# A change to a kernel

A Trainium2 kernel in Tile for eight cores. Each change is traced through the code before it is run; then its result is given, and at the end why.

## The inputs

From the reference program:

~~~python
kernel_name = 'mk_adaln_ffn_d1_seqx_r4_71960d'
~~~

The reference program's inputs, by name, type and shape, before any split over the cores:

~~~text
x: bfloat16 [64, 64, 1024]
cond_128: bfloat16 [64, 128]
fside_S_0: bfloat16 [64]
L0_cond_weight: bfloat16 [64, 16, 9]
L0_cond_c_weight: bfloat16 [64, 128]
L0_ffn_W: bfloat16 [1024, 1024]
L0_ffn_b: bfloat16 [1024]
L0_ffn_A: bfloat16 [8, 1024, 16]
L0_ffn_B: bfloat16 [8, 16, 1024]
L0_ffn_p_scores: bfloat16 [8]
~~~

## The kernel

This version passes the check below.

~~~python
from concourse import bass, mybir
from concourse.libnrt import (
    PhysicalAddress,
    get_dma_mask_from_physical,
    logical_to_physical_core_id,
)
F32 = mybir.dt.float32
BF16 = mybir.dt.bfloat16
ACT = mybir.ActivationFunctionType
ALU = mybir.AluOpType
P = 128
NB = 8
NT = 4
NP = 8
D = 1024
HALF = D // 2
QUART = D // 4
PH = ((0, 1), (2, 3, 4), (5, 6, 7))
PAIR = (0, 3, 2, 1)
L = NT - 1
PIECES = [
    (r, n, c, w)
    for c, n, w in ((0, 64, QUART), (QUART, 64, QUART), (HALF, 32, HALF))
    for r in range(0, P, n)
]
PIECES_H = (
    [(a, 0, 64, c, QUART) for c in (0, QUART) for a in range(2)],
    [(a, r, 32, 0, HALF) for a in range(2) for r in (0, 32)],
)
def input_shard_spec():
    return {
        "x": (("core_a", "core_b", "hbm"), None, None),
        "L0_ffn_W": (("core_a", "core_b", "hbm"), None),
        "L0_ffn_A": (("core_a", "core_b", "hbm"), None, None),
        "cond_128": (("core_a", "core_b", "hbm"), None),
    }
def kernel(tc, ins, outs):
    nc = tc.nc
    x, cond = ins["x"], ins["cond_128"]
    bias, cw, ccw = ins["fside_S_0"], ins["L0_cond_weight"], ins["L0_cond_c_weight"]
    W, bf, A, Bm, ps = (ins["L0_ffn_" + k] for k in ("W", "b", "A", "B", "p_scores"))
    x, cond, bias, cw, ccw, W, bf, A, Bm, ps = (
        h[tuple(slice(None) for _ in h.shape)] for h in (x, cond, bias, cw, ccw, W, bf, A, Bm, ps)
    )
    out_rows = outs[0][:, :, :].rearrange("n c l -> (n c) l").rearrange("(r t p) j -> t p r j", r=8, t=NT)
    with (
        tc.tile_pool(name="const", bufs=1) as cp,
        tc.tile_pool(name="work", bufs=2) as wp,
        tc.psum_pool(name="psb", bufs=1) as pb,
        tc.psum_pool(name="pss", bufs=2) as psm,
        tc.manual_schedule(),
    ):
        recv = [cp.tile([P, 7, D], BF16, name=f"recv{t}") for t in range(L)]
        recv_h = cp.tile([P, 2, 7, HALF], BF16, name="recv_h")
        K = [[pb.tile([P, 512], F32, name=f"K{i}{j}", tag=f"K{i}{j}") for j in range(2)] for i in range(3)]
        w_mine = cp.tile([P, D], BF16, name="w_mine")
        nc.sync.dma_start(out=w_mine[:], in_=W)
        w_nat = cp.tile([64, 16, 9], BF16, name="w_nat")
        nc.scalar.dma_start(out=w_nat[:], in_=cw)
        cols = [len(ph) * P + (0 if k else NP * 16) for k, ph in enumerate(PH)]
        mine = [cp.tile([P, n], BF16, name=f"mine{k}") for k, n in enumerate(cols)]
        wT = [cp.tile([P, 8, n], BF16, name=f"wT{k}") for k, n in enumerate(cols)]
        warm = cp.tile([P, 512], BF16, name="warm")
        nc.vector.memset(warm[:], 0.0)
        act_warm = cp.tile([1, 8], F32, name="act_warm")
        nc.vector.memset(act_warm[:], 1.0)
        nc.scalar.activation(act_warm[:], act_warm[:], ACT.Sqrt)
        ident = cp.tile([P, P], BF16, name="ident")
        nc.gpsimd.memset(ident[:], 0.0)
        nc.gpsimd.affine_select(
            out=ident[:], in_=ident[:], compare_op=ALU.not_equal, fill=1.0,
            base=0, pattern=[[-1, P]], channel_multiplier=1,
        )
        mask = cp.tile([64, 4], BF16, name="mask")
        nc.gpsimd.memset(mask[:], 1.0)
        nc.gpsimd.affine_select(
            out=mask[:], in_=mask[:], compare_op=ALU.is_ge, fill=0.0,
            base=0, pattern=[[-16, 4]], channel_multiplier=1,
        )
        nc.gpsimd.affine_select(
            out=mask[:], in_=mask[:], compare_op=ALU.is_ge, fill=0.0,
            base=15, pattern=[[16, 4]], channel_multiplier=-1,
        )
        with tc.collective(
            replica_groups=[list(range(8))], shared_outs=[w[:] for w in wT] + [r[:] for r in recv] + [recv_h[:]], sems=8 * NT + 2 + len(PH)
        ) as cc:
            bias_sb = cp.tile([1, 64], BF16, name="bias_sb")
            nc.gpsimd.dma_start(out=bias_sb[:], in_=bias.unsqueeze(0))
            pair = cp.tile([P, 2, 2, 64], F32, name="pair")
            x_pad = [cp.tile([P, D + 8], BF16, name=f"x{t}") for t in range(L)]
            ones = cp.tile([P, P], BF16, name="ones")
            nc.gpsimd.memset(ones[:], 1.0)
            odd, even, low = (cp.tile([P, 1], F32, name=k) for k in ("odd", "even", "low"))
            nc.vector.tensor_reduce(out=odd[:], in_=ident[:, 1::2], axis=mybir.AxisListType.X, op=ALU.add)
            nc.vector.tensor_reduce(out=even[:], in_=ident[:, 0::2], axis=mybir.AxisListType.X, op=ALU.add)
            trim = cp.tile([P, 2, 4], BF16, name="trim")
            for d, keep in enumerate((odd, even)):
                nc.vector.tensor_copy(out=trim[:, d], in_=keep[:].to_broadcast([P, 4]))
            pick = cp.tile([P, 8], BF16, name="pick")
            with nc.allow_low_precision("one term of the sum is not zero"):
                nc.vector.tensor_reduce(
                    out=pick[:], in_=ident[:].rearrange("p (a n) -> p n a", n=8),
                    axis=mybir.AxisListType.X, op=ALU.add,
                )
            nc.vector.tensor_reduce(
                out=low[:], in_=ident[:].rearrange("p (a h n) -> p a h n", h=2, n=8)[:, :, 1],
                axis=mybir.AxisListType.XY, op=ALU.add,
            )
            nc.vector.tensor_scalar(out=low[:], in0=low[:], scalar1=-1.0, scalar2=None, op0=ALU.mult)
            V_two = cp.tile([P, 15, 16], BF16, name="V_two")
            nc.gpsimd.memset(V_two[:], 0.0)
            x_two = [None, None] + [cp.tile([P, 2, D], BF16, name=f"xx{t}") for t in range(2, NT)]
            for t in range(2):
                nc.gpsimd.memset(x_pad[t][:, 0:4], 0.0)
                nc.gpsimd.memset(x_pad[t][:, D + 4 : D + 8], 0.0)
            def load_x(t, eng=nc.sync):
                eng.dma_start(
                    out=x_pad[t][:, 4 : D + 4],
                    in_=x[2 * PAIR[t] : 2 * PAIR[t] + 2].rearrange("n c l -> (n c) l"),
                )
            def load_two(t):
                for n2 in range(2):
                    row = (2 * PAIR[t] + n2) * 64 * D
                    nc.gpsimd.dma_start(
                        out=x_two[t][:, n2],
                        in_=bass.AP(x.tensor, x.offset + row - 4, [[D, 64], [8, 2], [1, D]]),
                    )
            def trim_two(t):
                ends = x_two[t][:].rearrange("p n (b l) -> p n b l", l=4)[:, :, 0 :: D // 4 - 1]
                nc.gpsimd.tensor_tensor(
                    out=ends, in0=ends, in1=trim[:].unsqueeze(1).to_broadcast([P, 2, 2, 4]), op=ALU.mult
                )
            a_nat = cp.tile([P, NP, 16], BF16, name="a_nat")
            nc.sync.dma_start(out=a_nat[:], in_=A.rearrange("e (b p) r -> b (e p) r", p=NP))
            load_x(0)
            cond_sb = cp.tile([NB, 128], BF16, name="cond_sb")
            nc.sync.dma_start(out=cond_sb[:], in_=cond)
            ccw_sb = cp.tile([64, 128], BF16, name="ccw_sb")
            nc.sync.dma_start(out=ccw_sb[:], in_=ccw)
            load_x(1)
            ps_sb = cp.tile([P, 1], BF16, name="ps_sb")
            nc.sync.dma_start(out=ps_sb[:], in_=ps.unsqueeze(1).to_broadcast([8, 16]).unsqueeze(2))
            b_sb = cp.tile([P, D], BF16, name="b_sb")
            nc.sync.dma_start(out=b_sb[:], in_=Bm.rearrange("e r o -> (e r) o"))
            bf_bc = cp.tile([P, D], BF16, name="bf_bc")
            def load_bias(eng, cs):
                eng.dma_start(
                    out=bf_bc[:, cs], in_=bf[cs].unsqueeze(0).to_broadcast([P, cs.stop - cs.start])
                )
            load_bias(nc.sync, slice(0, QUART))
            x_h = cp.tile([P, 2, HALF], BF16, name="x_h")
            bf_h = cp.tile([P, HALF], BF16, name="bf_h")
            def load_late():
                load_bias(nc.gpsimd, slice(QUART, D))
                load_two(2)
                load_x(2, nc.gpsimd)
                load_two(L)
            def dummy(n, cols=512):
                for _ in range(n):
                    nc.tensor.matmul(
                        K[0][0][:, 0:cols], lhsT=warm[:, 0:P], rhs=warm[:, 0:cols], start=True, stop=True
                    )
            dummy(5)
            dummy(1, 128)
            E = cp.tile([64, 9, 4, 16], BF16, name="E")
            def build_e(eng, k0, k1):
                n = k1 - k0
                eng.tensor_tensor(
                    out=E[:, k0:k1],
                    in0=w_nat[:, :, k0:k1].rearrange("o c k -> o k c").unsqueeze(2).to_broadcast([64, n, 4, 16]),
                    in1=mask[:].unsqueeze(1).unsqueeze(3).to_broadcast([64, n, 4, 16]),
                    op=ALU.mult,
                )
            build_e(nc.vector, 0, 4)
            def share_w():
                w_ps = [psm.tile([P, n, P], BF16, name="w_ps", tag="sm") for n in (2, 6)]
                for p in range(NP):
                    nc.tensor.transpose(w_ps[p > 1][:, p - 2 * (p > 1)], w_mine[:, p::8], ident[:])
                for k, ph in enumerate(PH):
                    p0 = ph[0] - 2 * (k > 0)
                    nc.scalar.copy(
                        out=mine[k][:, 0 : len(ph) * P],
                        in_=w_ps[k > 0][:, p0 : p0 + len(ph)].rearrange("b p j -> b (p j)"),
                    )
                nc.gpsimd.tensor_copy(out=mine[0][:, 2 * P :], in_=a_nat[:].rearrange("b p r -> b (p r)"))
                for k in range(len(PH)):
                    sem = cc.sems[8 * NT + 2 + k]
                    inc = cc.remote_dma_broadcast_einops(
                        wT[k][:], mine[k][:], remote_sem=sem, repeat="R p f -> S p R f"
                    )
                    cc.wait_inc(sem, inc, acquire=[wT[k][:]])
                load_late()
            a_sb = cp.tile([P, NP, 8, 16], BF16, name="a_sb")
            def copy_a():
                nc.vector.tensor_copy(
                    out=a_sb[:],
                    in_=wT[0][:, :, 2 * P :].rearrange("b e (p r) -> b p e r", p=NP),
                )
            def w_cols(p, c0, cn):
                k = max(k for k in range(len(PH)) if PH[k][0] <= p)
                q = (p - PH[k][0]) * P
                return wT[k][:, c0 // P : (c0 + cn) // P, q : q + P]
            share_w()
            sent = [[] for _ in range(8)]
            cT = cp.tile([P, 16, 8], BF16, name="cT")
            cw_T = cp.tile([P, 64], BF16, name="cw_T")
            hi = cp.tile([P, 64], BF16, name="hi")
            ctx = cp.tile([P, 64], BF16, name="ctx")
            def small():
                return psm.tile([P, 512], F32, name="zc", tag="sm")
            def ctx_t():
                c_ps = psm.tile([P, 72], BF16, name="c_ps", tag="sm")
                nc.tensor.transpose(c_ps[:, 0:8], cond_sb[:], ident[0:8, 0:8])
                nc.tensor.transpose(c_ps[:, 8:72], ccw_sb[:], ident[0:64, 0:64])
                nc.scalar.copy(out=cT[:], in_=c_ps[:, 0:8].unsqueeze(1).to_broadcast([P, 16, 8]))
                nc.scalar.copy(out=cw_T[:], in_=c_ps[:, 8:72])
            def ctx_m():
                ctx_ps = small()[:, 0:64]
                nc.tensor.matmul(
                    ctx_ps, lhsT=cT[:].rearrange("k a n -> k (a n)"), rhs=cw_T[:],
                    start=True, stop=False, skip_group_check=True,
                )
                nc.tensor.matmul(
                    ctx_ps, lhsT=ones[0:1, :], rhs=bias_sb[:], start=False, stop=True, skip_group_check=True,
                )
                nc.scalar.copy(out=hi[:], in_=ctx_ps)
                nc.vector.scalar_tensor_tensor(
                    out=ctx[:], in0=hi[:], scalar=low[:], in1=ctx_ps, op0=ALU.mult, op1=ALU.add,
                )
            build_e(nc.vector, 4, 9)
            v_ps = psm.tile([P, 9, 64], BF16, name="v_ps", tag="sm")
            V = cp.tile([P, 9, 64], BF16, name="V")
            for r in range(9):
                for a in range(2):
                    nc.tensor.transpose(
                        v_ps[64 * a : 64 * a + 64, 8 - r, :], E[:, r].rearrange("o g c -> o (g c)"),
                        ident[0:64, 0:64], tile_position=(0, 64 * a),
                    )
            dummy(1)
            ctx_t()
            nc.vector.tensor_copy(out=V[:], in_=v_ps[:])
            ps_f = cp.tile([P, 1], F32, name="ps_f")
            V_one = cp.tile([P, 9, 16], BF16, name="V_one")
            with nc.allow_low_precision("one term of the sum is not zero"):
                nc.vector.tensor_reduce(
                    out=V_one[:], in_=V[:].rearrange("p k (g o) -> p k o g", g=4),
                    axis=mybir.AxisListType.X, op=ALU.add,
                )
            for d in range(2):
                nc.sync.dma_start(
                    out=V_two[d::2, 7 * d : 7 * d + 8], in_=V_one[64 * d : 64 * d + 64, 1 - d : 9 - d]
                )
            def load_h():
                for h in range(2):
                    nc.gpsimd.dma_start(
                        out=x_h[:, h], in_=x[2 * PAIR[L] + h].rearrange("c (a l) -> a c l", a=2)
                    )
            yT = [cp.tile([P, NP, P], BF16, name=f"yT{t}") for t in range(NT)]
            order = [7] + [i for i in range(16) if i not in (7, 8)] + [8]
            def conv_mm(t, cps, mid=lambda: None):
                for i, s in enumerate(order):
                    if i == 6:
                        mid()
                    p0, p1 = max(0, s - 8), min(7, s)
                    r0, npz = 8 - s + p0, p1 - p0 + 1
                    for q in range(4):
                        n2, h = q // 2, q % 2
                        rows = slice(32 * q, 32 * q + 32)
                        nc.tensor.matmul(
                            cps[n2][h][:, p0 * 32 : (p1 + 1) * 32],
                            lhsT=x_pad[t][rows, s : s + 8 * 127 + 1 : 8],
                            rhs=V[rows, r0 : r0 + npz, h * 32 : h * 32 + 32],
                            start=i == 0, stop=False, tile_position=(32 * q, 0),
                            skip_group_check=True,
                        )
                for q in range(4):
                    n2, h = q // 2, q % 2
                    rows = slice(32 * q, 32 * q + 16)
                    n = 2 * PAIR[t] + n2
                    nc.tensor.matmul(
                        cps[n2][h][:, 0:256], lhsT=pick[rows, n : n + 1].to_broadcast([16, P]),
                        rhs=ctx[rows, h * 32 : h * 32 + 32].unsqueeze(1).to_broadcast([16, NP, 32]),
                        start=False, stop=True, tile_position=(32 * q, 0), skip_group_check=True,
                    )
            def two_mm(t, n2, banks, off):
                for s in range(9):
                    for g in range(4):
                        last = s == NP
                        rows = slice(32 * g, 32 * g + (16 if last else 32))
                        n = 2 * PAIR[t] + n2
                        nc.tensor.matmul(
                            banks[g][:, off : off + P],
                            lhsT=pick[rows, n : n + 1].to_broadcast([16, P]) if last else x_two[t][rows, n2, s : s + 8 * 127 + 1 : 8],
                            rhs=ctx[rows, 16 * g : 16 * g + 16]
                            .unsqueeze(1).to_broadcast([16, NP, 16]) if last else V_two[rows, 7 - s : 15 - s],
                            start=s == 0, stop=last, tile_position=(32 * g, 0), skip_group_check=True,
                        )
            def two_evac(t, n2, nn, banks, off, on_act):
                for g in range(4):
                    eng = nc.scalar.copy if g in on_act else nc.vector.tensor_copy
                    eng(
                        out=yT[t][:].rearrange("b p (n g o) -> b n p g o", n=2, g=4)[:, n2 : n2 + nn, :, g],
                        in_=banks[g][:, off : off + P * nn].rearrange("b (n p o) -> b n p o", n=nn, p=NP),
                    )
            def conv_evac(t, cps, on_act=(0, 1)):
                for q in range(4):
                    n2, h = q // 2, q % 2
                    o = n2 * 64 + h * 32
                    eng = nc.scalar.copy if q in on_act else nc.vector.tensor_copy
                    eng(
                        out=yT[t][:, :, o : o + 32],
                        in_=cps[n2][h][:, 0:256].rearrange("b (p o) -> b p o", p=NP),
                    )
            def z_mm(t, bank, off, c0, cn, ps=range(NP)):
                for p in ps:
                    nc.tensor.matmul(
                        bank[:, off : off + cn], lhsT=yT[t][:, p], rhs=w_cols(p, c0, cn),
                        start=p == 0, stop=p == NP - 1, skip_group_check=True,
                    )
            uT = [None] * NT
            def u_mm(t):
                u_ps = psm.tile([P, P], F32, name="u_ps", tag="sm")
                for p in range(NP):
                    nc.tensor.matmul(
                        u_ps[:], lhsT=a_sb[:, p].rearrange("b e r -> b (e r)"), rhs=yT[t][:, p],
                        start=p == 0, stop=p == NP - 1,
                    )
                uT[t] = wp.tile([P, P], BF16, name="uT")
                if t < 2:
                    nc.scalar.activation(uT[t][:], u_ps[:], ACT.Copy, scale=ps_f[:])
                else:
                    nc.vector.tensor_scalar(
                        out=uT[t][:], in0=u_ps[:], scalar1=ps_f[:], scalar2=None, op0=ALU.mult
                    )
            st = [cp.tile([P, 15], F32, name=f"st{t}") for t in range(NT)]
            def m_mm(t, m_ps):
                for j in range(2):
                    nc.tensor.matmul(
                        m_ps[j][:], lhsT=uT[t][:], rhs=b_sb[:, j * 512 : (j + 1) * 512],
                        start=True, stop=True,
                    )
                return m_ps
            m_sb = {}
            def m_evac(t, m_ps, step=None):
                s = st[t]
                if step != 1:
                    m_sb[t] = wp.tile([P, D], F32, name="m_sb")
                    for j in range(2):
                        js = slice(j * 512, (j + 1) * 512)
                        if t == 0 and j == 1:
                            nc.vector.tensor_copy(out=m_sb[t][:, js], in_=m_ps[j][:])
                        else:
                            nc.scalar.copy(out=m_sb[t][:, js], in_=m_ps[j][:])
                if step == 0:
                    return
                junk = wp.tile([P, D], BF16, name="junk")
                if t == 0:
                    for j in range(2):
                        js = slice(j * 512, (j + 1) * 512)
                        nc.scalar.activation(
                            junk[:, js], m_sb[t][:, js], ACT.Square, accum_out=s[:, 10 * j : 10 * j + 1]
                        )
                    nc.scalar.activation(s[:, 1:2], s[:, 0:1], ACT.Sqrt, bias=s[:, 10:11])
                else:
                    nc.scalar.activation(junk[:], m_sb[t][:], ACT.Square, accum_out=s[:, 0:1])
                    nc.scalar.activation(s[:, 1:2], s[:, 0:1], ACT.Sqrt)
                nc.gpsimd.tensor_scalar(
                    out=s[:, 2:3], in0=s[:, 1:2], scalar1=1e-6, scalar2=2.0, op0=ALU.add, op1=ALU.mult,
                )
            zb, zx = {}, {}
            def z_part(t, bank, i, c0, c1, last, between=None):
                if t not in zb:
                    zb[t] = wp.tile([P, D], F32, name="zb")
                    zx[t] = wp.tile([P, D], F32, name="zx")
                cs = slice(c0, c1)
                s = st[t]
                z = zb[t][:, cs]
                nc.vector.tensor_tensor(out=z, in0=bank[:, 0 : c1 - c0], in1=bf_bc[:, cs], op=ALU.add)
                junk = wp.tile([P, 512], BF16, name="junkz")
                k = 6 if last else 11 + i
                nc.scalar.activation(junk[:, 0 : c1 - c0], z, ACT.Square, accum_out=s[:, k : k + 1])
                if last:
                    nc.vector.reciprocal(s[:, 3:4], s[:, 2:3])
                    nc.vector.tensor_reduce(
                        out=s[:, 7:8], in_=s[:, 11:14], axis=mybir.AxisListType.X, op=ALU.add
                    )
                    between()
                eng = nc.vector if last else nc.gpsimd
                eng.tensor_tensor(
                    out=zx[t][:, cs], in0=z, in1=x_pad[t][:, 4 + c0 : 4 + c1], op=ALU.add
                )
            o_sb = [cp.tile([P, D], BF16, name=f"o{t}") for t in range(NT)]
            def fin(t, between=lambda: None):
                s = st[t]
                nc.scalar.activation(s[:, 8:9], s[:, 6:7], ACT.Sqrt, bias=s[:, 7:8])
                nc.vector.tensor_scalar(
                    out=s[:, 9:10], in0=s[:, 8:9], scalar1=s[:, 3:4], scalar2=1.0,
                    op0=ALU.mult, op1=ALU.min,
                )
                between()
                for j in range(4):
                    js = slice(j * QUART, (j + 1) * QUART)
                    nc.vector.scalar_tensor_tensor(
                        out=o_sb[t][:, js], in0=m_sb[t][:, js], scalar=s[:, 9:10], in1=zx[t][:, js],
                        op0=ALU.mult, op1=ALU.add,
                    )
                n = D if t == L - 1 else HALF
                send(
                    tc, cc, sent, t, False, recv[t], load_h if t == 0 else None,
                    [(out_rows[PAIR[t]][:, 0, c : c + n], o_sb[t][:, c : c + n]) for c in range(0, D, n)],
                    [
                        (8 * t + i, o_sb[t][r0 : r0 + rn, c0 : c0 + cn], recv[t][r0 : r0 + rn, :, c0 : c0 + cn],
                         out_rows[PAIR[t]][r0 : r0 + rn, 1:8, c0 : c0 + cn])
                        for i, (r0, rn, c0, cn) in enumerate(PIECES)
                    ],
                )
            def pair_build():
                nc.gpsimd.tensor_copy(
                    out=pair[:, 0], in_=ident[:].rearrange("p (a c) -> p a c", a=2)
                )
                nc.gpsimd.tensor_copy(out=pair[:, 1, 0], in_=ident[:, 64:128])
                nc.gpsimd.tensor_copy(out=pair[:, 1, 1], in_=ident[:, 0:64])
                nc.gpsimd.tensor_tensor(
                    out=pair[:, 0], in0=pair[:, 0], in1=pair[:, 1], op=ALU.add
                )
            def pair_sum(out, col, first, last):
                nc.tensor.matmul(
                    out, lhsT=pair[:, 0].rearrange("p a c -> p (a c)"), rhs=col, start=first, stop=last,
                    skip_group_check=True,
                )
            pair_build()
            conv_mm(0, (K[1], K[2]), ctx_m)
            nc.vector.tensor_copy(out=ps_f[:], in_=ps_sb[:])
            conv_evac(0, (K[1], K[2]), (0, 2))
            copy_a()
            side = [small(), small()]
            conv_mm(1, (side, K[0]))
            conv_evac(1, (side, K[0]), (0, 2))
            zA, zB = K[2]
            zD = K[0][1]
            zC = small()
            def z_all(ph, mid=lambda: None):
                z_mm(0, zA, 0, 0, 256, ph)
                z_mm(0, zD, 0, 256, 256, ph)
                mid()
                z_mm(0, zB, 0, 512, 256, ph)
                z_mm(0, zC, 0, 768, 256, ph)
            z_all(PH[0], lambda: u_mm(0))
            m_mm(0, K[1])
            m_evac(0, K[1])
            z_all(PH[1])
            u_mm(1)
            z_mm(0, zA, 0, 0, 256, PH[2])
            z_part(0, zA, 0, 0, 256, False)
            z_mm(0, zB, 0, 512, 256, PH[2])
            z_part(0, zB, 1, 512, 768, False)
            z_mm(0, zC, 0, 768, 256, PH[2])
            z_part(0, zC, 2, 768, 1024, False)
            z_mm(0, zD, 0, 256, 256, PH[2])
            z_part(0, zD, 3, 256, 512, True, lambda: None)
            trim_two(2)
            fin(0)
            a, b, c = 0, 2, 1
            for t in range(1, L):
                (zA, zB), banks, m_ps = K[a], K[b] + K[c], K[c]
                late = t == L - 1
                z_mm(t, zA, 0, 0, 256)
                m_mm(t, m_ps)
                m_evac(t, m_ps)
                z_mm(t, zA, 256, 256, 256)
                z_part(t, zA, 0, 0, 512, False)
                if not late:
                    for n2 in range(2):
                        two_mm(t + 1, n2, banks, P * n2)
                z_mm(t, zB, 0, 512, 256)
                if not late:
                    two_evac(t + 1, 0, 2, banks, 0, (0, 2))
                z_part(t, zB, 1, 512, 768, False)
                zC = small()
                z_mm(t, zC, 0, 768, 128)
                z_part(t, zC, 2, 768, 896, False)
                zC = small()
                z_mm(t, zC, 0, 896, 128)
                if late:
                    two_mm(L, 0, banks, 0)
                    more = K[a] + [small(), small()]
                    two_mm(L, 1, more, 0)
                z_part(t, zC, 3, 896, 1024, True, (lambda: None) if late else (lambda: u_mm(t + 1)))
                if late:
                    fin(t, lambda: two_evac(L, 0, 1, banks, 0, (0, 1, 2)))
                    two_evac(L, 1, 1, more, 0, range(4))
                else:
                    trim_two(L)
                    fin(t)
                    for h in range(2):
                        rows = slice(64 * h, 64 * h + 64)
                        nc.scalar.copy(out=bf_h[rows], in_=bf_bc[rows, HALF * h : HALF * h + HALF])
                    a, b, c = c, a, b
            o_h = cp.tile([P, 2, HALF], BF16, name="o_h")
            zbh = cp.tile([P, 2, HALF], F32, name="zbh")
            zxh = cp.tile([P, 2, HALF], F32, name="zxh")
            sq = [cp.tile([P, 3], F32, name=f"sq{h}") for h in range(2)]
            sh = [cp.tile([P, 2], F32, name=f"sh{h}") for h in range(2)]
            sums = [psm.tile([P, 2], F32, name=f"sums{h}", tag="sm") for h in range(2)]
            cut = (((0, 256), (256, 512)), ((0, 256), (256, 512)))
            def zh_mm(h, bank, k, ps=range(NP)):
                k0, k1 = cut[h][k]
                for p in ps:
                    for a in range(2):
                        nc.tensor.matmul(
                            bank[64 * a : 64 * a + 64, 0 : k1 - k0],
                            lhsT=yT[L][:, p, 64 * h : 64 * h + 64], rhs=w_cols(p, 512 * a + k0, k1 - k0),
                            start=p == 0, stop=p == NP - 1, tile_position=(0, 64 * a),
                            skip_group_check=True,
                        )
            def zh_part(h, bank, k):
                ks = slice(*cut[h][k])
                nc.vector.tensor_tensor(
                    out=zbh[:, h, ks], in0=bank[:, 0 : ks.stop - ks.start], in1=bf_h[:, ks], op=ALU.add
                )
                js = ks
                junk = wp.tile([P, HALF], BF16, name="junkh")
                nc.scalar.activation(
                    junk[:, js], zbh[:, h, js], ACT.Square, accum_out=sq[h][:, 1 + k : 2 + k]
                )
            def zx_part(eng, h, k):
                ks = slice(*cut[h][k])
                eng.tensor_tensor(
                    out=zxh[:, h, ks], in0=zbh[:, h, ks], in1=x_h[:, h, ks], op=ALU.add
                )
            def mh_mm(h, bank):
                for a in range(2):
                    nc.tensor.matmul(
                        bank[64 * a : 64 * a + 64, :], lhsT=uT[L][:, 64 * h : 64 * h + 64],
                        rhs=b_sb[:, a * HALF : (a + 1) * HALF], start=True, stop=True,
                        tile_position=(0, 64 * a), skip_group_check=True,
                    )
                junk = wp.tile([P, HALF], BF16, name="junkz")
                nc.scalar.activation(junk[:], bank[:], ACT.Square, accum_out=sq[h][:, 0:1])
            mn = cp.tile([P, 6], F32, name="mn")
            def mh_sum(h, n):
                pair_sum(sums[h][:, 0:n], sq[h][:, 0:n], True, False)
                nc.scalar.activation(mn[:, h : h + 1], sums[h][:, 0:1], ACT.Sqrt)
            def mh_norm(h):
                nc.vector.tensor_scalar(
                    out=mn[:, 2 + h : 3 + h], in0=mn[:, h : h + 1], scalar1=1e-6, scalar2=2.0,
                    op0=ALU.add, op1=ALU.mult,
                )
                nc.vector.reciprocal(mn[:, 4 + h : 5 + h], mn[:, 2 + h : 3 + h])
            def z_sum(h, k):
                pair_sum(sums[h][:, 1:2], sq[h][:, 1 + k : 2 + k], k == 0, k == 1)
            def z_root(h):
                s = sh[h]
                z_sum(h, 1)
                nc.scalar.activation(s[:, 0:1], sums[h][:, 1:2], ACT.Sqrt)
            def z_norm(h):
                s = sh[h]
                nc.vector.tensor_scalar(
                    out=s[:, 1:2], in0=s[:, 0:1], scalar1=mn[:, 4 + h : 5 + h], scalar2=1.0,
                    op0=ALU.mult, op1=ALU.min,
                )
            def fin_h(h, m_ps):
                s = sh[h]
                for k in range(2):
                    ks = slice(k * QUART, (k + 1) * QUART)
                    nc.vector.scalar_tensor_tensor(
                        out=o_h[:, h, ks], in0=m_ps[:, ks], scalar=s[:, 1:2], in1=zxh[:, h, ks],
                        op0=ALU.mult, op1=ALU.add,
                    )
                rows = out_rows[PAIR[L]][64 * h : 64 * h + 64]
                send(
                tc, cc, sent, L + h, h == 1, recv_h, None,
                    [(rows[:, 0].rearrange("c (a l) -> a c l", a=2), o_h[:, h])],
                    [
                        (8 * L + 4 * h + i, o_h[64 * a + r : 64 * a + r + n, h, c : c + w],
                         recv_h[64 * a + r : 64 * a + r + n, h, :, c : c + w],
                         rows[r : r + n, 1:8, a * HALF + c : a * HALF + c + w])
                        for i, (a, r, n, c, w) in enumerate(PIECES_H[h])
                    ],
                )
            (zA, zB), (m0, m1), (y0, y1) = K[b], K[c], K[a]
            zh_mm(0, zA, 0)
            zh_part(0, zA, 0)
            zx_part(nc.gpsimd, 0, 0)
            u_mm(L)
            zh_mm(0, zB, 1, range(4))
            mh_mm(0, m0)
            zh_mm(0, zB, 1, range(4, NP))
            zh_part(0, zB, 1)
            zx_part(nc.gpsimd, 0, 1)
            zh_mm(1, y0, 0, range(3))
            mh_sum(0, 2)
            mh_norm(0)
            zh_mm(1, y0, 0, range(3, NP))
            z_root(0)
            zh_part(1, y0, 0)
            zx_part(nc.gpsimd, 1, 0)
            z_norm(0)
            mh_mm(1, m1)
            fin_h(0, m0)
            zh_mm(1, y1, 1)
            mh_sum(1, 1)
            zh_part(1, y1, 1)
            z_sum(1, 0)
            mh_norm(1)
            zx_part(nc.vector, 1, 1)
            z_root(1)
            z_norm(1)
            fin_h(1, m1)
def send(tc, cc, sent, k, last, recv, load, own, pieces):
    nc = tc.nc
    for arm in tc.SwitchCoreId([mybir.EngineType.Pool, mybir.EngineType.SP], n=256):
        rank = arm.logical % 8
        base = arm.logical - rank
        node = arm.node_id_4
        root = logical_to_physical_core_id(base, node, trn_type="TRN2")
        if rank == 0:
            inc = 0
            for r in range(1, 8):
                ph = logical_to_physical_core_id(base + r, node, trn_type="TRN2")
                inc += bin(get_dma_mask_from_physical(ph, root)).count("1")
            if load:
                load()
            if k == 0:
                cc.wait_entry_barrier(synchronizes=[recv[:]])
            for dst, src in own:
                nc.sync.dma_start(out=dst, in_=src)
            for sem, _, land, dst in pieces:
                cc.wait_inc(cc.sems[sem], inc, acquire=[land])
                nc.sync.dma_start(out=dst, in_=land)
        else:
            pa = PhysicalAddress.from_phys(root, node_id=node)
            mask = get_dma_mask_from_physical(arm.pa.phys, root)
            done = cc.sems[8 * NT + k % 2]
            for sem, src, land, _ in pieces:
                cc.remote_dma(
                    land[:, rank - 1, :], src, remote_sem=cc.sems[sem], local_sem=done,
                    pid=pa.pnc, routing_id=pa.rid, dma_engine_mask=mask,
                )
            if load:
                load()
            sent[rank].append((done, bin(mask).count("1") * len(pieces), [p[1] for p in pieces]))
            while len(sent[rank]) > (0 if last else 1):
                sem, n, srcs = sent[rank].pop(0)
                cc.wait_inc(sem, n, acquire_for_writing=srcs, block_collective=True)
~~~

## The check

Each version is built for the chip and then run in the instruction-level simulator with its race detector on. The run must end, and the outputs must be finite and agree with the reference within bounds. A version can fail by a data race, a semaphore race, a deadlock, NaN or inf, wrong values, a read of memory that it has not written, or a refusal by the build. The simulator fills memory that was never written with NaN and refuses most reads of bytes that still belong to an earlier tile. Tile gives a tile its slot at its first write; tiles of one tag take their slots in the order in which the code first writes them, while other ready work may be reordered; a deadlock over slots is found when the kernel is built.

## Change 1, to the kernel above

~~~diff
--- before.py
+++ after.py
@@ -25,7 +25,7 @@
 ]
 PIECES_H = (
     [(a, 0, 64, c, QUART) for c in (0, QUART) for a in range(2)],
-    [(a, r, 32, 0, HALF) for a in range(2) for r in (0, 32)],
+    [(a, 0, 64, c, QUART) for c in (0, QUART) for a in range(2)],
 )
 def input_shard_spec():
     return {
@@ -57,6 +57,8 @@
         nc.sync.dma_start(out=w_mine[:], in_=W)
         w_nat = cp.tile([64, 16, 9], BF16, name="w_nat")
         nc.scalar.dma_start(out=w_nat[:], in_=cw)
+        bf_q = cp.tile([P, QUART], BF16, name="bf_q")
+        nc.scalar.dma_start(out=bf_q[0::32], in_=bf.rearrange("(q c) -> q c", q=4))
         cols = [len(ph) * P + (0 if k else NP * 16) for k, ph in enumerate(PH)]
         mine = [cp.tile([P, n], BF16, name=f"mine{k}") for k, n in enumerate(cols)]
         wT = [cp.tile([P, 8, n], BF16, name=f"wT{k}") for k, n in enumerate(cols)]
@@ -125,7 +127,12 @@
                         out=x_two[t][:, n2],
                         in_=bass.AP(x.tensor, x.offset + row - 4, [[D, 64], [8, 2], [1, D]]),
                     )
-            def trim_two(t):
+            def trim_two(t, on_act=False):
+                if on_act:
+                    for keep, c0 in ((odd, 0), (even, D - 4)):
+                        end = x_two[t][:, :, c0 : c0 + 4]
+                        nc.scalar.activation(end, end, ACT.Copy, scale=keep[:])
+                    return
                 ends = x_two[t][:].rearrange("p n (b l) -> p n b l", l=4)[:, :, 0 :: D // 4 - 1]
                 nc.gpsimd.tensor_tensor(
                     out=ends, in0=ends, in1=trim[:].unsqueeze(1).to_broadcast([P, 2, 2, 4]), op=ALU.mult
@@ -143,18 +150,23 @@
             b_sb = cp.tile([P, D], BF16, name="b_sb")
             nc.sync.dma_start(out=b_sb[:], in_=Bm.rearrange("e r o -> (e r) o"))
             bf_bc = cp.tile([P, D], BF16, name="bf_bc")
-            def load_bias(eng, cs):
-                eng.dma_start(
-                    out=bf_bc[:, cs], in_=bf[cs].unsqueeze(0).to_broadcast([P, cs.stop - cs.start])
-                )
-            load_bias(nc.sync, slice(0, QUART))
+            def spread_bias():
+                for q in range(4):
+                    row = slice(32 * q, 32 * q + 1)
+                    nc.tensor.matmul(
+                        K[0][q % 2][:, q // 2 * QUART : q // 2 * QUART + QUART], lhsT=ones[row], rhs=bf_q[row],
+                        start=True, stop=True, tile_position=(32 * q, 0), skip_group_check=True,
+                    )
+            def copy_bias(eng, h):
+                eng(
+                    out=bf_bc[:].rearrange("p (a h c) -> p h a c", a=2, h=2)[:, h],
+                    in_=K[0][h][:].rearrange("p (a c) -> p a c", a=2),
+                )
             x_h = cp.tile([P, 2, HALF], BF16, name="x_h")
             bf_h = cp.tile([P, HALF], BF16, name="bf_h")
             def load_late():
-                load_bias(nc.gpsimd, slice(QUART, D))
                 load_two(2)
                 load_x(2, nc.gpsimd)
-                load_two(L)
             def dummy(n, cols=512):
                 for _ in range(n):
                     nc.tensor.matmul(
@@ -236,9 +248,10 @@
                         v_ps[64 * a : 64 * a + 64, 8 - r, :], E[:, r].rearrange("o g c -> o (g c)"),
                         ident[0:64, 0:64], tile_position=(0, 64 * a),
                     )
-            dummy(1)
+            spread_bias()
             ctx_t()
             nc.vector.tensor_copy(out=V[:], in_=v_ps[:])
+            copy_bias(nc.scalar.copy, 0)
             ps_f = cp.tile([P, 1], F32, name="ps_f")
             V_one = cp.tile([P, 9, 16], BF16, name="V_one")
             with nc.allow_low_precision("one term of the sum is not zero"):
@@ -251,6 +264,7 @@
                     out=V_two[d::2, 7 * d : 7 * d + 8], in_=V_one[64 * d : 64 * d + 64, 1 - d : 9 - d]
                 )
             def load_h():
+                load_two(L)
                 for h in range(2):
                     nc.gpsimd.dma_start(
                         out=x_h[:, h], in_=x[2 * PAIR[L] + h].rearrange("c (a l) -> a c l", a=2)
@@ -429,6 +443,7 @@
                     skip_group_check=True,
                 )
             pair_build()
+            copy_bias(nc.vector.tensor_copy, 1)
             conv_mm(0, (K[1], K[2]), ctx_m)
             nc.vector.tensor_copy(out=ps_f[:], in_=ps_sb[:])
             conv_evac(0, (K[1], K[2]), (0, 2))
@@ -441,25 +456,26 @@
             zC = small()
             def z_all(ph, mid=lambda: None):
                 z_mm(0, zA, 0, 0, 256, ph)
-                z_mm(0, zD, 0, 256, 256, ph)
+                z_mm(0, zB, 0, 256, 256, ph)
                 mid()
-                z_mm(0, zB, 0, 512, 256, ph)
-                z_mm(0, zC, 0, 768, 256, ph)
+                z_mm(0, zC, 0, 512, 256, ph)
+                z_mm(0, zD, 0, 768, 256, ph)
             z_all(PH[0], lambda: u_mm(0))
             m_mm(0, K[1])
             m_evac(0, K[1])
             z_all(PH[1])
-            u_mm(1)
             z_mm(0, zA, 0, 0, 256, PH[2])
             z_part(0, zA, 0, 0, 256, False)
-            z_mm(0, zB, 0, 512, 256, PH[2])
-            z_part(0, zB, 1, 512, 768, False)
-            z_mm(0, zC, 0, 768, 256, PH[2])
-            z_part(0, zC, 2, 768, 1024, False)
-            z_mm(0, zD, 0, 256, 256, PH[2])
-            z_part(0, zD, 3, 256, 512, True, lambda: None)
-            trim_two(2)
-            fin(0)
+            z_mm(0, zB, 0, 256, 256, PH[2])
+            z_part(0, zB, 1, 256, 512, False)
+            z_mm(0, zC, 0, 512, 256, PH[2])
+            z_part(0, zC, 2, 512, 768, False)
+            z_mm(0, zD, 0, 768, 256, PH[2])
+            z_part(0, zD, 3, 768, 1024, True, lambda: None)
+            def mid():
+                u_mm(1)
+                trim_two(2, True)
+            fin(0, mid)
             a, b, c = 0, 2, 1
             for t in range(1, L):
                 (zA, zB), banks, m_ps = K[a], K[b] + K[c], K[c]
@@ -502,7 +518,7 @@
             sq = [cp.tile([P, 3], F32, name=f"sq{h}") for h in range(2)]
             sh = [cp.tile([P, 2], F32, name=f"sh{h}") for h in range(2)]
             sums = [psm.tile([P, 2], F32, name=f"sums{h}", tag="sm") for h in range(2)]
-            cut = (((0, 256), (256, 512)), ((0, 256), (256, 512)))
+            cut = (((0, 256), (256, 512)), ((0, 384), (384, 512)))
             def zh_mm(h, bank, k, ps=range(NP)):
                 k0, k1 = cut[h][k]
                 for p in ps:
~~~

### Trace

1. The hunks, in the diff's order.
 - `PIECES_H[1]` becomes four 64-row, 256-column pieces.
 - A new const tile `bf_q` [128,256] is filled on partitions 0, 32, 64, 96 by a DMA from the scalar queue.
 - `trim_two` gains a ScalarE form.
 - `load_bias` is replaced by `spread_bias` (four matmuls into K[0][0] and K[0][1]) and `copy_bias`. `load_late` loses the bias and `load_two(L)`.
 - `dummy(1)` becomes `spread_bias()`. `copy_bias(…, 0)` goes on ScalarE after `ctx_t`, and `copy_bias(…, 1)` on VectorE before `conv_mm(0…)`.
 - `load_two(L)` moves into `load_h`.
 - The t=0 banks are permuted (zB, zC, zD). `u_mm(1)` and `trim_two(2, True)` move into `fin(0, mid)`.
 - `cut[1]` becomes (0,384),(384,512).

2. `PIECES_H[1]`: is the output still covered, and are the semaphores still in range? The entries are (0,0,64,0,256), (1,0,64,0,256), (0,0,64,256,256), (1,0,64,256,256). They cover both halves a, all 64 rows and all 512 columns. There are four pieces as before, so `8 * L + 4 * h + i` runs 28..31, below the `done` pair 32, 33. Sender count and receiver `inc` both come from the mask popcounts. Covered.

3. `bf_q`: the source is `bf.rearrange("(q c) -> q c", q=4)`, shape [4,256]; the destination `bf_q[0::32]` is 4 partitions by 256. Only those four rows are read, by `rhs=bf_q[row]` with row 0, 32, 64, 96, so the unwritten partitions are never touched. `ones` is set by the gpsimd memset before the call.

4. Does the bias mapping come out right? For q=0 the output is K[0][0] columns 0:256; q=1, K[0][1] 0:256; q=2, K[0][0] 256:512; q=3, K[0][1] 256:512. `copy_bias(h)` writes `(a h c)` column a·512+h·256+c from K[0][h] column a·256+c, with q = 2a+h. Column block q receives bias block q. A one-row product with 1.0 keeps the bf16 value. Values are right if the matmuls land intact.

5. Can those matmuls be in flight together in one bank? Each has `tile_position=(32 * q, 0)` and one contraction row, so q=0..3 use four disjoint row tiles, and each writes 128 partitions by 256 columns. q=0 and q=2 both write K[0][0], all four quadrants; q=1 and q=3 both write K[0][1]. Each K tile is 512 F32, one 2 KiB bank.

6. What separates q=0 from q=2? Only q=1, which is in a third row tile and another bank. The Trainium skill's TensorE page says matmuls in distinct row groups run concurrently with starts about 4 ns apart. A 256-column stream lasts about 107 ns warm, so q=2 begins roughly 8 ns after q=0 and both stream into the same bank. Alternating `q % 2` separates neighbours only.

7. Does queue order close that? Matmuls start and finish in program order, but that does not stop overlap. The PSUM page of the Trainium skill says that different row tiles may not access one bank at the same time, that software must synchronise them, and that the measured result is a collision error with 4 or more columns. Disjoint columns do not help, since the conflict is by bank and quadrant. Between two TensorE instructions Tile gives queue order and no wait. No read by another engine lies between q=0 and q=2: `copy_bias` follows all four.

8. Do other printed matmuls share a bank this way? `conv_mm` writes `cps[n2][h]`, one bank for each q; `two_mm` writes `banks[g]`, one for each g. In `ctx_m` the 128-row matmul and the one-row one share array rows. The `v_ps` transposes all use row 0. So `spread_bias` is the only place where disjoint row tiles meet in a bank.

9. Neighbours of `spread_bias` in K[0]: the earlier dummies use 128 rows, overlapping every row tile. `conv_mm(1, (side, K[0]))` writes K[0] after both copies have read it, a cross-engine dependence that Tile tracks. ScalarE reads K[0][0] and VectorE K[0][1], in different banks. These close.

10. `trim_two(2, True)`: are both ends trimmed the same way? `0 :: D // 4 - 1` selects blocks 0 and 255, columns 0:4 and 1020:1024, with odd and even. The ScalarE form uses the same columns and `scale=keep[:]` [128,1] F32. `load_two(2)` precedes it in `load_late`, and `two_mm(2…)` follows in t=1.

11. Moved `load_two(L)`: `load_h` runs in every arm of `send` in `fin(0)`, in the rank 0 branch as well as the other. `trim_two(L)` comes in t=1 and `two_mm(L…)` in t=2, so x_two[3] is written before its first read. The row offset 2·64·1024−4 is inside x.

12. Slots of tag "sm": side, side, u_ps(0) in `mid`, then zC at its first write, the same order as before. Later u_ps(1) is written after the activation that reads u_ps(0). No cycle. For t=0 the parts cover 0, 256, 512 and 768, one bank each; accumulators go to columns 11, 12, 13 and 6.

13. `cut[1]`: `w_cols(p, 512a, 384)` gives three 128-blocks and `w_cols(p, 512a+384, 128)` gives one; 384 F32 fit a bank. `zh_part` and `zx_part` take the same slices, and `fin_h(1)` reads zxh after both.

14. Weighing: data coverage, slots, semaphores and moved loads close. What stays open is q=0 against q=2 in K[0][0] and q=1 against q=3 in K[0][1]: unordered TensorE writes from different row tiles to one bank, on every core. The remaining doubt is whether the simulator's detector separates writes by row tile or accepts queue order. The forecast is a PSUM bank conflict in `spread_bias`, reported as a data race.

Verdict before the run: it fails with a data race (chance of passing: 39 in 100).

### Result

The version failed with a data race.

~~~text
concourse.bass_interp.WorkerRaceCondition: Worker process crashed during simulation: 1 (exit code 1), 2 (exit code 1), 3 (exit code 1), 4 (exit code 1), 5 (exit code 1), 6 (exit code 1), 7 (exit code 1), 8 (exit code 1)
Worker 1 raised bass_rust.PsumBankConflict: PSUM bank conflict (core 0): PE WRITE(K00_112) and the earlier PE WRITE(K00_112) both use PSUM bank 0, partitions 0-31, and nothing orders them: the earlier instruction is PE instruction #66 and engine PE is only synchronized with PE instructions through #16. PSUM collision: two Tensor Engine matmuls from different row tiles (stationary operands at SBUF partitions 0 and 64, tiling mode 32x128) write the same PSUM bank quadrant (partitions 0-127 and 0-127) without ordering. The PE array runs different row tiles of one tiling mode concurrently; on trn2 [cut]
Prior Instruction I-247 :  PE Matmult wait:S[DMAHW2_88]>=16 out=[dt.float32@K00_112_set:[[512, 128], [1, 256]]] in=[dt.bfloat16@bf_q_122_set:[[256, 1], [1, 256]], dt.bfloat16@ones_153_set:[[128, 1], [1, 128]]] start_tensor_calc=True stop_tensor_calc=True tile_size=(32, 128) tile_position=(0, 0) ldweights=False  layer=timed_kernel
Current Instruction I-249 :  PE Matmult out=[dt.float32@K00_112_set+256:[[512, 128], [1, 256]]] in=[dt.bfloat16@bf_q_122_set+16384:[[256, 1], [1, 256]], dt.bfloat16@ones_153_set+8192:[[128, 1], [1, 128]]] start_tensor_calc=True stop_tensor_calc=True tile_size=(32, 128) tile_position=(64, 0) ldweights=False  layer=timed_kernel
Prior Instruction Traceback:
File "kernel.py", line 251, in kernel
spread_bias()
File "kernel.py", line 156, in spread_bias
nc.tensor.matmul(
~~~

## Trying a fix

Steps 5 to 7 found it: I-247 is q=0 at tile_position (0, 0), I-249 is q=2 at (64, 0), both in K00, bank 0. q=1 and q=3 repeat it in K[0][1]. Keeping the bias on partition 0 puts all four products in one row tile.

~~~diff
--- before.py
+++ after.py
@@ -58,6 +58,6 @@
         w_nat = cp.tile([64, 16, 9], BF16, name="w_nat")
         nc.scalar.dma_start(out=w_nat[:], in_=cw)
-        bf_q = cp.tile([P, QUART], BF16, name="bf_q")
-        nc.scalar.dma_start(out=bf_q[0::32], in_=bf.rearrange("(q c) -> q c", q=4))
+        bf_q = cp.tile([1, D], BF16, name="bf_q")
+        nc.scalar.dma_start(out=bf_q[:], in_=bf.unsqueeze(0))
         cols = [len(ph) * P + (0 if k else NP * 16) for k, ph in enumerate(PH)]
         mine = [cp.tile([P, n], BF16, name=f"mine{k}") for k, n in enumerate(cols)]
@@ -153,8 +153,8 @@
             def spread_bias():
                 for q in range(4):
-                    row = slice(32 * q, 32 * q + 1)
+                    cs = slice(q * QUART, q * QUART + QUART)
                     nc.tensor.matmul(
-                        K[0][q % 2][:, q // 2 * QUART : q // 2 * QUART + QUART], lhsT=ones[row], rhs=bf_q[row],
-                        start=True, stop=True, tile_position=(32 * q, 0), skip_group_check=True,
+                        K[0][q % 2][:, q // 2 * QUART : q // 2 * QUART + QUART], lhsT=ones[0:1], rhs=bf_q[:, cs],
+                        start=True, stop=True, tile_position=(0, 0), skip_group_check=True,
                     )
             def copy_bias(eng, h):
~~~

All four products now run in row tile 0, so queue order suffices in both banks. Column blocks and copies are unchanged, and a later start clears bits, not the finished data. bf_q grows from 512 to 2048 bytes per partition; the printed tiles total roughly 173 KB, below the usable space. The remaining risk is a second fault hidden by this early one, in the moved load_two(L), the ScalarE trim or the new cut. Chance of passing: 85 in 100.

The patched version passed the check.

The pass confirms that four products in one row tile need only queue order in K[0][0] and K[0][1]. The patch cures the fault and keeps the matmul bias. It gives up the overlap of four row tiles and makes `bf_q` four times as wide. The printed code shows no other place to mend. `load_two(L)`, the ScalarE trim and `cut[1]` passed only together, and the patched version was not run on a chip.

## Why change 1 failed

The deciding rule is on the Trainium skill's PSUM page: different row tiles may not write one bank at the same time, and software must order them. The conflict goes by bank and quadrant, so disjoint columns do not help, and Tile adds only queue order between two TensorE instructions. Before the change the bias came by DMA, and `dummy(1)` used all 128 rows.

A chip would be harmed: that page records error 1004 for such writes at 4 or more fp32 columns per matmul.

The trace in hindsight. The forecast was right, and by the real cause; steps 5 to 7 decided it. The result settles the doubt left in step 14: the detector separates TensorE writes by row tile and does not accept queue order between two different row tiles of one tiling mode in one bank quadrant. It names only q=0 with q=2; q=1 with q=3 in K[0][1] has the same shape by the code and was not reported.

To carry over. When a change adds matmuls at different row positions of `tile_position`, list the PSUM bank that each one writes and look for two row tiles of one tiling mode in one bank and quadrant with no wait or explicit drain that orders them; disjoint columns, or a matmul to another bank in between, do not order them.
